# A change to a kernel

A Trainium2 kernel in raw Bass. Each change is traced through the code before it is run; then its result is given, and at the end why.

## The kernel

This version passes the check below. Parts that the changes do not touch are left out, as marked.

~~~python
from contextlib import ExitStack
import concourse.bass as bass
from concourse import mybir
F32 = mybir.dt.float32
F32R = mybir.dt.float32r
U8 = mybir.dt.uint8
I32 = mybir.dt.int32
ALU = mybir.AluOpType
ACT = mybir.ActivationFunctionType
AX = mybir.AxisListType
P = 128
MASKED = 2.0 ** 100
# ... lines 13 to 18 left out
def terms(a_hi, a_lo, b_hi, b_lo):
    return ((a_hi, b_hi), (a_lo, b_hi), (a_hi, b_lo))
def halves(bank):
    return bank.rearrange("p (a n) -> p a n", a=2)
# ... lines 23 to 28 left out
        self.half = sb(f"{name}_half", [P, n], I32)
        self.root = sb(f"{name}_root", [P, 3, n], F32)
        self.step = sem(f"{name}_step")
class Buffers:
    def __init__(self, sb, sem, i, KC, N, D):
        NT, DT = N // P, D // P
# ... lines 35 to 70 left out
def xattn_ffn_kernel(nc, a, out):
    B, N, D = a["x"].shape
    C = a["ctxT"].shape[1]
    KC = C // 2
    H = 16
    HD0 = D // H
    A1 = a["w_q"].shape[1]
    HD1 = A1 // H
    E, S, _ = a["slots"].shape
    HID = a["w1"].shape[2]
    NT = N // P
    DT = D // P
# ... lines 83 to 89 left out
    HT = HID // P
    HP = H // 2
    BH = B // 2
    assert N == 256 and D == 256 and S == P and HD0 == 16 and HD1 == 64 and B == 8 and HT == 8
    x1_dram = nc.dram_tensor("x1_dram", (B, P, NT, D), F32, kind="Internal").ap()
    slots_dram = nc.dram_tensor("slots_dram", (E, P, DT, B, S), F32, kind="Internal").ap()
    comb_dram = nc.dram_tensor("comb_dram", (B, P, E, N), F32, kind="Internal").ap()
    eo_dram = nc.dram_tensor("eo_dram", (E, P, B, D), F32, kind="Internal").ap()
    with ExitStack() as ctx:
        place = ExitStack()
        def sb(name, shape, dt):
            return place.enter_context(nc.sbuf_tensor(name, shape, dt))
        def sem(name):
            return ctx.enter_context(nc.semaphore(name))
# ... lines 104 to 110 left out
        u1 = Buffers(sb, sem, "_1", KC, N, D)
        slot_norm = Norm(sb, sem, "slot_norm", E)
# ... lines 113 to 116 left out
        wk0 = sb("wk0", [KC, 2, 2, 2 * D], F32R)
        wv0 = sb("wv0", [KC, 2, 2, D], F32R)
        wo0 = sb("wo0", [P, 2, G, D], F32R)
        snT = sb("snT", [P, 2, DT, M], F32R)
        rT_hi = sb("rT_hi", [P, DT, N], F32R)
        rT_lo = sb("rT_lo", [P, DT, N], F32R)
# ... lines 123 to 140 left out
        with ExitStack() as sub:
            raw0 = sub.enter_context(nc.sbuf_tensor("raw0", [P, 3584], F32))
            slot_raw = sub.enter_context(nc.sbuf_tensor("slot_raw", [P, E, D], F32))
        comb = sb("comb", [P, NT, M], F32)
        comb_stat = sb("comb_stat", [P, 3, NT], F32)
# ... lines 146 to 159 stand in the diff
        eo = sb("eo", [P, 2, 2, 2, D], F32)
        place.close()
# ... lines 162 to 174 stand in the diff
        x2 = sb("x2", [P, NT, D], F32)
        x2_bias = sb("x2_bias", [P, NT, D], F32)
        x2_res = sb("x2_res", [P, NT, D], F32)
        x3n = sb("x3n", [P, NT, D], F32)
        x3 = sb("x3", [P, NT, D], F32)
        b_out = sb("b_out_sb", [P, D], F32)
        mu = sb("mu_sb", [P, 2, 2, DT], F32)
        xs = sb("xs", [P, DT, N + 1], F32)
        gate = sb("gate", [P, NT, D], F32)
        scratch = sb("scratch", [P, 2, DT, N], F32)
        ka_hi = sb("ka_hi", [P, DT, N], F32R)
        ka_lo = sb("ka_lo", [P, DT, N], F32R)
        y_out = sb("y_out", [P, NT, D], F32)
        comb_s = sb("comb_s", [P, 2, E // 2, N], F32R)
        eo_s = sb("eo_s", [P, 2, E // 2, D], F32R)
        v1_hi = sb("v1_hi", [P, NT, A1], F32R)
        v1_lo = sb("v1_lo", [P, NT, A1], F32R)
        mixed = sb("mixed", [P, 2, DT, N], F32)
# ... lines 193 to 199 stand in the diff
        small_loaded = sem("small_loaded")
        consts_made = sem("consts_made")
        w0_hi = sem("w0_hi")
        w0_lo = sem("w0_lo")
# ... lines 204 to 222 left out
        sl_loaded = sem("sl_loaded")
        w1_loaded = sem("w1_loaded")
        w2_loaded = sem("w2_loaded")
        b_loaded = sem("b_loaded")
        e_hi = sem("e_hi")
        e_lo_dve = sem("e_lo_dve")
        e_lo_pool = sem("e_lo_pool")
        h_ready = sem("h_ready")
        gelu_done = sem("gelu_done")
        h_hi_made = sem("h_hi_made")
# ... lines 233 to 239 stand in the diff
        tables_loaded = sem("tables_loaded")
        tables_made = sem("tables_made")
        comb_loaded = sem("comb_loaded")
        eo_loaded = sem("eo_loaded")
# ... lines 244 to 261 left out
        block = ctx.enter_context(nc.Block())
        NU1 = H + PAIRS
        SPLIT_STEPS = (0, 1, 3, 4)
        HU = 2 * HT
        NSPLIT = 10
        def at(b, per, k):
            return b * per + max(k, 0)
        def end_part(engine, i):
            engine.drain().then_inc(part_done[i], 1)
            engine.wait_ge(part_done[i], 5)
# ... lines 272 to 277 left out
        def since(v):
            return max(v, 0) if isinstance(v, int) else v
        def pe_unit_transposes(pe, w, u, m):
            pe.wait_ge(w.norm_ready, since(u + 1))
            pe.wait_ge(w.prob_lo_ready, since(u - 1))
# ... lines 283 to 300 left out
        def act_unit_exp(act, w, u, m):
# ... lines 302 to 304 left out
            for q in range(2):
                last = nc.scalar.activation(w.ex[:, m, q, :], halves(ps_s[:, m % 2, :])[:, q, :], ACT.Exp,
                                            bias=w.neg_max[:, m, q:q + 1], accum_out=w.row_sum[:, m, q:q + 1])
# ... lines 308 to 322 left out
        def dve_lo(dst, full, hi):
            return nc.vector.tensor_tensor(dst, full, hi.bitcast(F32), ALU.subtract)
# ... lines 325 to 381 left out
        def base_of(uses, b):
# ... lines 383 to 385 left out
            for i in range(3):
                before, own, after = count(i, 1), count(i, 0), count(i, -1)
# ... lines 388 to 401 left out
        RAW = {"wq0": slice(0, 1024), "wk0": slice(1024, 2048), "wv0": slice(2048, 2560), "wo0": slice(2560, 3584)}
# ... lines 403 to 420 left out
        def part1_pe(pe):
# ... lines 422 to 436 left out
            def use_g(b, has, n):
# ... lines 438 to 450 left out
                elif kind in ("q", "k"):
                    if kind == "k":
                        pe.wait_ge(w.ctx_lo_made, b + off + 1)
                    wt, src_hi, src_lo = (wq0, w.xT_hi, w.xT_lo) if kind == "q" else (wk0, w.ctxT_hi, w.ctxT_lo)
                    for i2 in range(2):
                        cols = slice((2 * int(k) + i2) * P, (2 * int(k) + i2 + 1) * P)
                        prods = [p for c in range(2) for p in terms(wt[:, 0, c, cols], wt[:, 1, c, cols],
# ... lines 458 to 460 left out
                elif kind == "v":
                    cols = slice(int(k) * P, int(k) * P + P)
                    for t in range(NT):
                        tt = slice(t * P, t * P + P)
                        prods = [p for c in range(2) for p in terms(w.ctxT_hi[:, c, tt], w.ctxT_lo[:, c, tt],
# ... lines 466 to 468 left out
                elif kind == "logit":
                    t, half = int(k) % 2, int(k) // 2
                    tt, m = slice(t * P, t * P + P), slice(half * 512, half * 512 + 512)
                    prods = [p for c in range(DT) for p in terms(rT_hi[:, c, tt], rT_lo[:, c, tt],
# ... lines 473 to 500 left out
            def product(b, has, n):
# ... lines 502 to 524 left out
                else:
# ... lines 526 to 534 left out
                    for d in range(DT):
                        dd = slice(d * P, d * P + P)
                        prods = [p for t in range(NT) for p in terms(xr_hi[:, t, dd], xr_lo[:, t, dd],
# ... lines 538 to 560 left out
        def part1_act(act):
# ... lines 562 to 567 left out
            def copy_g(b, has, n):
# ... lines 569 to 594 left out
                elif kind == "logit":
                    t, half = int(k) % 2, int(k) // 2
# ... lines 597 to 660 left out
        def part1_dve(dve):
# ... lines 662 to 684 left out
            for i, (name, wt, kp, scale, loaded) in enumerate((("wq0", wq0, P, HD0 ** -0.5, wq0_loaded),
# ... lines 686 to 688 left out
                full = raw0[0:kp, RAW[name]]
                hi = wt[:, 0, :, :].rearrange("p c n -> p (c n)")
                lo = wt[:, 1, :, :].rearrange("p c n -> p (c n)")
# ... lines 692 to 831 left out
        def part1_sp(sp):
# ... lines 833 to 843 left out
            def move_half(b, batch, has, j):
# ... lines 845 to 849 left out
                for i in range(GH):
                    rows, hh = slice(RH * i, RH * i + RH), slice(2 * GH * j + i, 2 * GH * (j + 1), GH)
                    for dst, at_row, src in ((q_rows, 0, q_mix), (q_rows, RH, q_mix), (k_rows, 0, k_hi), (k_rows, RH, k_lo)):
                        sp.dma_start(dst[at_row:at_row + RH, hh, :].bitcast(F32), src[rows, gg, :].bitcast(F32)).then_inc(qk_moved[j], 16)
                sp.dma_start(k_rows[2 * RH:2 * RH + 1, 2 * GH * j:2 * GH * (j + 1), :].bitcast(F32),
                             mask_bias[0:1, batch, :].bitcast(F32).unsqueeze(1).to_broadcast([1, 2 * GH, N])).then_inc(qk_moved[j], 16)
            sp.wait_ge(mask_made, 1)
            def turn(b, has):
                if 1 in has:
                    sp.wait_ge(w.xn_made, b + 1)
                    sp.sem_inc(sp_passed, 1)
                    sp.dma_start(w.x_in[:, :, :], a["x"][b + 1, :, :].rearrange("(t p) d -> p t d", p=P)).then_inc(w.x_loaded, 16)
                    sp.wait_ge(w.ctx_lo_made, b + 1)
                    sp.sem_inc(sp_passed, 1)
# ... lines 864 to 867 left out
                if -1 in has:
                    sp.wait_ge(w.sum_taken, b)
                    sp.sem_inc(sp_passed, 1)
                    sp.dma_start(x1_dram[b - 1, :, :, :], x1[:, :, :]).then_inc(x1_stored, 16)
                if 0 in has:
                    sp.wait_ge(w.sum_taken, b)
                    sp.sem_inc(sp_passed, 1)
# ... lines 875 to 879 left out
        def split_pieces():
            def w1_piece(i):
                cols = slice(i * 2 * P, (i + 1) * 2 * P)
                return w1_raw[:, :, cols], w1_s[:, 0, :, cols], w1_s[:, 1, :, cols]
            def w2_piece(i):
                rows = slice(2 * i, 2 * i + 2)
                return w2_raw[:, rows, :], w2_s[:, 0, rows, :], w2_s[:, 1, rows, :]
            def sl_piece(i):
                cols = slice(i * 512, i * 512 + 512)
                return sl_raw[:, :, cols], sl_s[:, 0, :, cols], sl_s[:, 1, :, cols]
            pieces = [(sl_loaded, sl_piece(0))]
            for i in range(4):
                pieces += [(w1_loaded, w1_piece(i)), (w2_loaded, w2_piece(i))]
            return pieces + [(sl_loaded, sl_piece(1))]
# ... lines 894 to 1002 stand in the diff
               a["w_q"].rearrange("(c p) n -> p c n", c=2), HD1 ** -0.5),
              (wk1[:, :, :, :].rearrange("p s c n -> p s (c n)"), eo_flat, KC, 2,
               a["w_k"].rearrange("(c p) n -> p c n", c=2), 1.0),
              (wv1[:, :, :, :].rearrange("p s c n -> p s (c n)"), comb_flat, KC, 2,
               a["w_v"].rearrange("(c p) n -> p c n", c=2), 1.0),
              (wo1[:, :, :, :].rearrange("p s c n -> p s (c n)"), eo_flat, P, HP,
# ... lines 1009 to 1014 stand in the diff
            (11, 1): ("mix_k", -1, 1, 0), (12, 0): ("mix_r", -1, 0, 1), (12, 1): ("pair0", 1, 1, 1),
            (13, 1): ("v0", 1, 1, 1), (14, 0): ("mix_v", -1, 0, 1), (14, 1): ("pair1", 1, 1, 1),
            (15, 0): ("v1", 1, 1, 1)}
        def unit3(b, n):
            if isinstance(b, int) and ((b <= 0 and n < 0) or b < 0 or (b == B and n >= 0)):
                return None
            return b * H + n
        def pair_of(n):
            return ((n - 6) // 2, 0) if n >= 6 else ((n + H - 6) // 2, -1)
        def has_pair(b, off):
# ... lines 1025 to 1031 stand in the diff
                if use is None:
                    return
                name, off, _, by_act, by_dve = use
                pe.wait_ge(w.g_hi, by_act)
                pe.wait_ge(w.g_lo, by_dve)
                nb = b + off
                if name[:7] == "experts":
                    half = int(name[7])
                    pe.wait_ge(cs_lo, nb * PAIRS + 2 * half + 2)
                    pe.wait_ge(es_lo, nb * PAIRS + 2 * half + 2)
                    for t in range(NT):
                        tt = slice(t * P, t * P + P)
                        for e in range(E // 2):
                            for k, (l, r) in enumerate(terms(comb_s[:, 0, e, tt], comb_s[:, 1, e, tt],
                                                             eo_s[:, 0, e, :], eo_s[:, 1, e, :])):
                                last = nc.tensor.matmul(halves(ps_g)[:, t, :], l, r, start=e == 0 and k == 0,
                                                        stop=e == E // 2 - 1 and k == 2)
                elif name[0] == "v":
                    t, half = int(name[1]) % 2, int(name[1]) // 2
                    pe.wait_ge(w.ctx_lo_made, nb + 1)
                    tt, m = slice(t * P, t * P + P), slice(half * 512, half * 512 + 512)
                    prods = [p for c in range(2) for p in terms(w.ctxT_hi[:, c, tt], w.ctxT_lo[:, c, tt],
                                                                wv1[:, 0, c, m], wv1[:, 1, c, m])]
                    for k, (l, r) in enumerate(prods):
                        last = nc.tensor.matmul(ps_g, l, r, start=k == 0, stop=k == 5)
                elif name[:4] == "pair":
                    p = int(name[4])
                    pe.wait_ge(w.ctx_lo_made, nb + 1)
                    cols = slice(p * P, p * P + P)
                    for i, (wt, hi, lo) in enumerate(((wq1, w.xT_hi, w.xT_lo), (wk1, w.ctxT_hi, w.ctxT_lo))):
                        prods = [x for c in range(2) for x in terms(wt[:, 0, c, cols], wt[:, 1, c, cols],
# ... lines 1063 to 1071 left out
                elif name == "mix_k":
                    pe.wait_ge(mix_lo_made, nb + 1)
                    for m in range(DT):
                        mm = slice(m * P, m * P + P)
                        prods = [x for c in range(DT) for x in terms(wf[:, 0, 1, c, mm], wf[:, 1, 1, c, mm],
# ... lines 1077 to 1079 left out
                else:
                    if name == "mix_v":
                        pe.wait_ge(ka_lo_made, nb + 1)
                    i, hi, lo = (0, mix_hi[:, 0], mix_lo[:, 0]) if name == "mix_r" else (2, ka_hi, ka_lo)
                    for t in range(NT):
                        tt = slice(t * P, t * P + P)
                        prods = [x for c in range(DT) for x in terms(hi[:, c, tt], lo[:, c, tt],
# ... lines 1087 to 1090 left out
            def scores(b, has, n):
# ... lines 1092 to 1097 left out
                pe.wait_ge(w.exp_ready, since(unit3(b, n) - 1))
# ... lines 1099 to 1105 left out
            def product(b, has, n):
# ... lines 1107 to 1109 left out
                if h % 2 == 0:
                    pe.wait_ge(w.oT_lo_ready, since(nb * HP + p - 1))
# ... lines 1112 to 1115 left out
                cols = slice(p * P, p * P + P)
                prods = [x for k in range(NT) for x in terms(v1_hi[:, k, cols], v1_lo[:, k, cols],
                                                             w.prob_hi[:, n % 2, k, :], w.prob_lo[:, n % 2, k, :])]
                for k, (l, r) in enumerate(prods):
                    last = nc.tensor.matmul(halves(ps_o[:, p % 2, :])[:, h % 2, :], l, r, start=k == 0, stop=k == 5)
                last.then_inc(w.pv_done, 1)
            def turn(b, has):
                for n in range(H):
# ... lines 1124 to 1128 left out
                    if n % 2 == 1:
                        p, off = pair_of(n - 1)
                        if has_pair(b, off):
                            pe_out_proj(pe, w, b + off, p, HP, wo1)
                    if unit3(b, n - 4) is not None:
                        product(b, has, n - 4)
                    use_g(b, has, (n, 1))
# ... lines 1136 to 1145 stand in the diff
                    return
                name, off, number, _, _ = use
                nb = b + off
                act.wait_ge(w.g_ready, number + 1)
                if name[0] == "v":
                    t, half = int(name[1]) % 2, int(name[1]) // 2
                    act.wait_ge(w.pv_done, since(nb * H - (H // 2 if half == 0 else 0)))
                    nc.scalar.activation(v1_hi[:, t, half * 512:half * 512 + 512], ps_g, ACT.Copy).then_inc(w.g_hi, 1)
                elif name[:4] == "pair":
                    p = int(name[4])
                    act.wait_ge(w.scores_ready, since(nb * H + 2 * p - 2))
                    nc.scalar.activation(qk_hi[:, p % 2, :, :], halves(ps_g), ACT.Copy).then_inc(w.g_hi, 1)
                elif name == "xT":
                    nc.scalar.activation(w.xT_hi[:, :, :], halves(ps_g), ACT.Copy).then_inc(w.g_hi, 1)
                elif name == "shift":
                    act.wait_ge(mix_made, nb)
                    nc.scalar.activation(xs[:, :, 1:N + 1], halves(ps_g), ACT.Copy).then_inc(w.g_hi, 1)
# ... lines 1163 to 1165 left out
            def turn(b, has):
                for n in range(H):
# ... lines 1168 to 1170 left out
                    if n % 2 == 0:
                        p, off = pair_of(n)
                        if has_pair(b, off):
                            act.wait_ge(w.pv_done, (b + off) * H + 2 * p + 2)
                            act.wait_ge(w.oproj_done, since((b + off) * HP + p - 1))
# ... lines 1176 to 1182 left out
                    if n in SPLIT_STEPS and 1 in has:
                        c = SPLIT_STEPS.index(n)
                        ee, to = slice(2 * c, 2 * c + 2), slice(2 * (c % 2), 2 * (c % 2) + 2)
# ... lines 1186 to 1190 left out
                        nc.scalar.activation(comb_s[:, 0, to, :], comb_raw[:, ee, :], ACT.Copy).then_inc(cs_hi, 1)
                        act.wait_ge(eo_loaded, b * 16 + 32)
                        nc.scalar.activation(eo_s[:, 0, to, :], eo_raw[:, ee, :], ACT.Copy).then_inc(cs_hi, 1)
                    if n == 9 and -1 in has:
                        act.wait_ge(mix_made, b)
                        act.wait_ge(w.g_ready, base_of(USES3, b)[0])
                        nc.scalar.activation(mix_hi[:, :, :, :], mixed[:, :, :, :], ACT.Copy).then_inc(mix_hi_made, 1)
                    if n == 11 and 1 in has:
# ... lines 1199 to 1201 left out
                        nc.scalar.activation(w.ctxT_hi[:, :, :], w.ctxT[:, :, :], ACT.Copy).then_inc(w.ctx_hi_made, 1)
                    if n == 13 and -1 in has:
                        act.wait_ge(ksq_done, b)
                        nc.scalar.activation(ka_hi[:, :, :], scratch[:, 1, :, :], ACT.Copy).then_inc(ka_hi_made, 1)
# ... lines 1206 to 1208 left out
                if -1 in has:
                    act.wait_ge(out_made, b)
                    act.dma_start(out[b - 1, :, :].rearrange("(t p) d -> p t d", p=P), y_out[:, :, :]).then_inc(out_stored, 16)
            turns(act, turn)
# ... lines 1213 to 1223 stand in the diff
                nc.vector.tensor_scalar(mu[:, i, 1, :], mu[:, i, 0, :], -1.0, 1.0, ALU.mult, ALU.add).then_inc(tables_made, 1)
            def read_g(b, has, key):
                use = use_of(USES3, b, has, key)
                if use is None or not USES3[key][3]:
                    return
                name, off, number, by_act, _ = use
# ... lines 1230 to 1234 left out
                if name == "experts0":
                    dve.wait_ge(w.x_loaded, nb * 16 + 16)
                    dve.wait_ge(x2_made, nb)
                    nc.vector.tensor_tensor(x2_half[:, :, :], halves(ps_g), w.x_in[:, :, :], ALU.add).then_inc(w.g_lo, 1)
                elif name == "experts1":
                    dve.wait_ge(x2_biased, nb)
                    dve.wait_ge(w.g_lo, use_of(USES3, b, has, (1, 1))[4] + 1)
                    nc.vector.tensor_tensor(x2[:, :, :], halves(ps_g), x2_half[:, :, :], ALU.add).then_inc(w.g_lo, 1)
                elif name[0] == "v":
                    t, half = int(name[1]) % 2, int(name[1]) // 2
                    m = slice(half * 512, half * 512 + 512)
                    dve_lo(v1_lo[:, t, m], ps_g, v1_hi[:, t, m]).then_inc(w.g_lo, 1)
                elif name[:4] == "pair":
                    p = int(name[4])
                    dve_lo(qk_lo[:, p % 2, :, :], halves(ps_g), qk_hi[:, p % 2, :, :]).then_inc(w.g_lo, 1)
                elif name == "xT":
                    dve_lo(w.xT_lo[:, :, :], halves(ps_g), w.xT_hi[:, :, :]).then_inc(w.g_lo, 1)
                elif name == "mix_r":
                    dve.wait_ge(out_made, nb)
                    nc.vector.tensor_scalar(gate[:, :, :], halves(ps_g), -1.0, EXP_MAX, ALU.mult, ALU.min).then_inc(w.g_lo, 1)
                else:
                    dve.wait_ge(gate_step, nb * 2 + 2)
                    nc.vector.tensor_tensor(gate[:, :, :], halves(ps_g), gate[:, :, :], ALU.mult).then_inc(w.g_lo, 1)
            def turn(b, has):
                for n in range(H):
# ... lines 1260 to 1321 left out
                    if n == 12 and -1 in has:
                        dve.wait_ge(w.g_hi, use_of(USES3, b, has, (11, 1))[3] + 1)
                        nc.vector.tensor_tensor(scratch[:, 1, :, :], scratch[:, 0, :, :], scratch[:, 0, :, :],
                                                ALU.mult).then_inc(ksq_done, 1)
                    if n == 13 and -1 in has:
                        dve.wait_ge(gate_exp, b)
                        nc.vector.tensor_scalar(gate[:, :, :], gate[:, :, :], 1.0, None, ALU.add).then_inc(gate_step, 1)
# ... lines 1329 to 1331 left out
                    if n == 15 and -1 in has:
                        dve.wait_ge(w.g_lo, use_of(USES3, b, has, (14, 0))[4] + 1)
                        dve.wait_ge(out_stored, b * 16 - 16)
                        nc.vector.tensor_tensor(y_out[:, :, :], gate[:, :, :], x3[:, :, :], ALU.add).then_inc(out_made, 1)
            turns(dve, turn)
        def part3_pool(pool):
            w = u3
            pool.wait_ge(tables_loaded, 32)
            def turn(b, has):
                for n in range(H):
                    if unit3(b, n - 1) is not None:
                        pool_unit_norm(pool, w, unit3(b, n - 1), (n - 1) % 4)
                    if n in SPLIT_STEPS and 1 in has:
                        c = SPLIT_STEPS.index(n)
                        ee, to = slice(2 * c, 2 * c + 2), slice(2 * (c % 2), 2 * (c % 2) + 2)
                        pool.wait_ge(cs_hi, (b + 1) * 2 * PAIRS + 2 * c + 2)
                        nc.gpsimd.tensor_tensor(eo_s[:, 1, to, :], eo_raw[:, ee, :], eo_s[:, 0, to, :].bitcast(F32),
                                                ALU.subtract).then_inc(es_lo, 1)
                    if n == 1 and 0 in has:
                        pool.wait_ge(x2_made, b + 1)
                        pool.wait_ge(x2_moved, b)
                        nc.gpsimd.tensor_tensor(x2_bias[:, :, :], x2[:, :, :],
                                                b_out[:, :].unsqueeze(1).to_broadcast([P, NT, D]),
                                                ALU.add).then_inc(x2_biased, 1)
                    if n == 9 and -1 in has:
                        pool.wait_ge(mix_hi_made, b)
                        nc.gpsimd.tensor_tensor(mix_lo[:, :, :, :].rearrange("p i c n -> p (i c n)"),
                                                mixed[:, :, :, :].rearrange("p i c n -> p (i c n)"),
                                                mix_hi[:, :, :, :].rearrange("p i c n -> p (i c n)").bitcast(F32),
                                                ALU.subtract).then_inc(mix_lo_made, 1)
                    if n == 11 and 1 in has:
                        pool.wait_ge(w.ctx_hi_made, b + 2)
                        nc.gpsimd.tensor_tensor(w.ctxT_lo[:, :, :], w.ctxT[:, :, :], w.ctxT_hi[:, :, :].bitcast(F32),
                                                ALU.subtract).then_inc(w.ctx_lo_made, 1)
                    if n == 13 and -1 in has:
                        pool.wait_ge(ka_hi_made, b)
                        nc.gpsimd.tensor_tensor(ka_lo[:, :, :], scratch[:, 1, :, :], ka_hi[:, :, :].bitcast(F32),
                                                ALU.subtract).then_inc(ka_lo_made, 1)
# ... lines 1370 to 1383 stand in the diff
                    sp.sem_inc(sp_passed, 1)
                    sp.dma_start(w.x_in[:, :, :], x1_dram[b + 1, :, :, :]).then_inc(w.x_loaded, 16)
                    sp.wait_ge(cs_lo, (b + 1) * PAIRS)
                    sp.sem_inc(sp_passed, 1)
                    sp.dma_start(comb_raw[:, :, :], comb_dram[b + 1, :, :, :]).then_inc(comb_loaded, 16)
                    sp.wait_ge(es_lo, (b + 1) * PAIRS)
                    sp.sem_inc(sp_passed, 1)
                    sp.dma_start(eo_raw[:, :, :], eo_dram[:, :, b + 1, :].rearrange("e p d -> p e d")).then_inc(eo_loaded, 16)
                    sp.wait_ge(w.ctx_lo_made, b + 1)
                    sp.sem_inc(sp_passed, 1)
# ... lines 1394 to 1397 left out
        def _(pe):
            part1_pe(pe)
            end_part(pe, 0)
            part2_pe(pe)
# ... lines 1402 to 1404 left out
        def _(act):
            part1_act(act)
            end_part(act, 0)
            part2_act(act)
# ... lines 1409 to 1411 left out
        def _(dve):
# ... lines 1413 to 1418 left out
        def _(pool):
# ... lines 1420 to 1425 left out
        def _(sp):
# ... lines 1427 to 1431 left out
def kernel(**inputs):
# ... lines 1433 to 1444 left out
    b1 = i["L0_ffn_b1"]
# ... lines 1446 to 1479 left out
~~~

## The check

Each version is built for the chip and then run in the instruction-level simulator with its race detector on. The run must end, and the outputs must be finite and agree with the reference within bounds. A version can fail by a data race, a semaphore race, a deadlock, NaN or inf, wrong values, a read of memory that it has not written, or a refusal by the build. The simulator fills memory that was never written with NaN and refuses most reads of bytes that still belong to an earlier tile. The race detector takes semaphore waits and drains, with what follows from them, as order. Queue order serves between TensorE's matmuls and transposes, except in the row-tile case below; on another engine it does not order a compute instruction's write after an earlier compute instruction's read, whatever the distance. It also counts as data races, when nothing orders them, two engines on one PSUM bank and 32-partition quadrant, reads included; two matmuls from different row tiles of one tiling mode into one bank and quadrant; and two Pool instructions in which different Q7 cores both read or both write the same 16 partitions, the cores being counted from each operand's start partition. A wait on an engine's compute instruction covers its earlier compute instructions. Most reads of SBUF or PSUM bytes last written under another tensor's name are refused, padding included.

## Change 1, to the kernel above

~~~diff
--- before.py
+++ after.py
@@ -146,14 +146,23 @@
         combT = sb("combT", [P, E, N], F32)
         slot_out = sb("slot_out", [P, PAIRS, DT, N], F32)
         place.close()
+        def both(name, shape, dt):
+            return ctx.enter_context(nc.sbuf_tensor(name, shape, dt))
+        wq1 = both("wq1", [P, 2, DT, A1], F32R)
+        wk1 = both("wk1", [KC, 2, 2, A1], F32R)
+        wv1 = both("wv1", [KC, 2, 2, A1], F32R)
+        wo1 = both("wo1", [P, 2, HP, D], F32R)
+        wf = both("wf_sb", [P, 2, 3, DT, D], F32R)
+        comb_raw = both("comb_raw", [P, E, N], F32)
+        eo_raw = both("eo_raw", [P, E, D], F32)
         w1_raw = sb("w1_raw", [P, DT, HID], F32)
         w2_raw = sb("w2_raw", [P, HT, D], F32)
         sl_raw = sb("sl_raw", [P, DT, B * S], F32)
         w1_s = sb("w1_s", [P, 2, DT, HID], F32R)
         w2_s = sb("w2_s", [P, 2, HT, D], F32R)
         sl_s = sb("sl_s", [P, 2, DT, B * S], F32R)
-        b1_sb = sb("b1_sb", [P, HT], F32)
-        b2_sb = sb("b2_sb", [P, D], F32)
+        b1_sb = sb("b1_sb", [P, E, HT], F32)
+        b2_sb = sb("b2_sb", [P, E, D], F32)
         h_raw = sb("h_raw", [P, 2, 512], F32)
         h_hi = sb("h_hi", [P, 4, 512], F32R)
         h_lo = sb("h_lo", [P, 4, 512], F32R)
@@ -162,13 +171,6 @@
         u3 = Buffers(sb, sem, "_3", KC, N, D)
         x2_norm = Norm(sb, sem, "x2_norm", NT)
         x3_norm = Norm(sb, sem, "x3_norm", NT)
-        wq1 = sb("wq1", [P, 2, DT, A1], F32R)
-        wk1 = sb("wk1", [KC, 2, 2, A1], F32R)
-        wv1 = sb("wv1", [KC, 2, 2, A1], F32R)
-        wo1 = sb("wo1", [P, 2, HP, D], F32R)
-        wf = sb("wf_sb", [P, 2, 3, DT, D], F32R)
-        comb_raw = sb("comb_raw", [P, E, N], F32)
-        eo_raw = sb("eo_raw", [P, E, D], F32)
         qk_hi = sb("qk_hi", [P, 2, 2, N], F32R)
         qk_lo = sb("qk_lo", [P, 2, 2, N], F32R)
         x2_half = sb("x2_half", [P, NT, D], F32)
@@ -193,7 +195,7 @@
         mix_hi = sb("mix_hi", [P, 2, DT, N], F32R)
         mix_lo = sb("mix_lo", [P, 2, DT, N], F32R)
         place.close()
-        dve_passed, sp_passed = sem("dve_passed"), sem("sp_passed")
+        dve_passed, sp_passed, act_passed = sem("dve_passed"), sem("sp_passed"), sem("act_passed")
         part_done = [sem(f"part_done{i}") for i in range(2)]
         wq0_loaded, wk0_loaded, wv0_loaded, wo0_loaded = (sem(f"{n}0_loaded") for n in ("wq", "wk", "wv", "wo"))
         slots_loaded = sem("slots_loaded")
@@ -233,7 +235,7 @@
         h_lo_made = sem("h_lo_made")
         eo_part = sem("eo_part")
         eo_made = sem("eo_made")
-        eo_stored = sem("eo_stored")
+        eo_stored = [sem(f"eo_stored{i}") for i in range(2)]
         raw_loaded = [sem("raw_loaded0"), sem("raw_loaded1")]
         w3_hi = sem("w3_hi")
         w3_lo = sem("w3_lo")
@@ -894,109 +896,6 @@
         PIECES = split_pieces()
         h_banks = [ps_s[:, 0, :], ps_s[:, 1, :], ps_t[:, 0, :], ps_t[:, 1, :]]
         eo_banks = [ps_o, ps_yg]
-        def part2_pe(pe):
-            with pe.Fori(0, E) as e:
-                for n in range(HU + 2):
-                    if n < HU:
-                        half, hc = n // HT, n % HT
-                        if n == 0:
-                            pe.wait_ge(e_lo_dve, at(e, 2, 2))
-                        elif n < HT and n % 2 == 0:
-                            pe.wait_ge(e_lo_pool, at(e, 8, n))
-                        elif n == HT:
-                            pe.wait_ge(e_lo_pool, at(e, 8, 8))
-                        pe.wait_ge(gelu_done, at(e, HU, n - 3))
-                        cols, m = slice(hc * P, hc * P + P), slice(half * 512, half * 512 + 512)
-                        prods = [p for c in range(DT) for p in terms(w1_s[:, 0, c, cols], w1_s[:, 1, c, cols],
-                                                                     sl_s[:, 0, c, m], sl_s[:, 1, c, m])]
-                        for k, (l, r) in enumerate(prods):
-                            last = nc.tensor.matmul(h_banks[n % 4], l, r, start=k == 0, stop=k == 5)
-                        last.then_inc(h_ready, 1)
-                    if n >= 2:
-                        u = n - 2
-                        half, hc = u // HT, u % HT
-                        pe.wait_ge(h_lo_made, at(e, HU, u + 1))
-                        if hc % 2 == 0 and half == 0:
-                            pe.wait_ge(e_lo_pool, at(e, 8, hc + 1))
-                        if hc == 0:
-                            pe.wait_ge(eo_made, at(e, 4, 0))
-                        for i in range(BH):
-                            ss = slice(i * S, i * S + S)
-                            for k, (l, r) in enumerate(terms(h_hi[:, u % 4, ss], h_lo[:, u % 4, ss],
-                                                             w2_s[:, 0, hc, :], w2_s[:, 1, hc, :])):
-                                last = nc.tensor.matmul(halves(eo_banks[half][:, i // 2, :])[:, i % 2, :], l, r,
-                                                        start=hc == 0 and i % 2 == 0 and k == 0,
-                                                        stop=hc == HT - 1 and k == 2, skip_group_check=True)
-                        last.then_inc(eo_part, 1)
-        def part2_act(act):
-            def split_hi(e, i):
-                loaded, (full, hi, _) = PIECES[i]
-                act.wait_ge(loaded, at(e, 16, 16))
-                act.wait_ge(h_ready, at(e, HU, 0))
-                act.wait_ge(eo_part, at(e, HU, 0))
-                nc.scalar.activation(hi, full, ACT.Copy).then_inc(e_hi, 1)
-            with act.Fori(0, E) as e:
-                for i in range(3):
-                    split_hi(e, i)
-                for n in range(HU):
-                    if n == 0:
-                        act.wait_ge(b_loaded, at(e, 32, 32))
-                    act.wait_ge(h_ready, at(e, HU, n + 1))
-                    act.wait_ge(h_lo_made, at(e, HU, n - 1))
-                    nc.scalar.activation(h_raw[:, n % 2, :], h_banks[n % 4], ACT.Gelu,
-                                         bias=b1_sb[:, n % HT:n % HT + 1]).then_inc(gelu_done, 1)
-                    if n + 3 < NSPLIT:
-                        split_hi(e, n + 3)
-                for half in range(2):
-                    act.wait_ge(eo_made, at(e, 4, 2 * half + 2))
-                    act.dma_start(eo_dram_of(e)[:, half * BH:half * BH + BH, :],
-                                  eo[:, half, :, :, :].rearrange("p a i d -> p (a i) d")).then_inc(eo_stored, 16)
-            act.wait_ge(eo_stored, 16 * 2 * E)
-        def eo_dram_of(e):
-            return eo_dram[e, :, :, :]
-        def part2_dve(dve):
-            with dve.Fori(0, E) as e:
-                for i in range(2):
-                    _, (full, hi, lo) = PIECES[i]
-                    dve.wait_ge(e_hi, at(e, NSPLIT, i + 1))
-                    dve_lo(lo, full, hi).then_inc(e_lo_dve, 1)
-                for n in range(HU + 3):
-                    if n < HU:
-                        dve.wait_ge(gelu_done, at(e, HU, n + 1))
-                        dve.wait_ge(eo_part, at(e, HU, n - 3))
-                        nc.vector.tensor_copy(h_hi[:, n % 4, :], h_raw[:, n % 2, :]).then_inc(h_hi_made, 1)
-                        dve.wait_ge(h_hi_made, at(e, HU, n + 1))
-                        dve_lo(h_lo[:, n % 4, :], h_raw[:, n % 2, :], h_hi[:, n % 4, :]).then_inc(h_lo_made, 1)
-                    if n in (HT + 2, HU + 2):
-                        half = (n - 2) // HT - 1
-                        dve.wait_ge(eo_part, at(e, HU, HT * (half + 1)))
-                        dve.wait_ge(eo_stored, at(e, 32, 0))
-                        dve.wait_ge(b_loaded, at(e, 32, 32))
-                        for i in range(2):
-                            nc.vector.tensor_tensor(eo[:, half, i, :, :], halves(eo_banks[half][:, i, :]),
-                                                    b2_sb[:, :].unsqueeze(1).to_broadcast([P, 2, D]),
-                                                    ALU.add).then_inc(eo_made, 1)
-        def part2_pool(pool):
-            with pool.Fori(0, E) as e:
-                for i in range(2, NSPLIT):
-                    _, (full, hi, lo) = PIECES[i]
-                    pool.wait_ge(e_hi, at(e, NSPLIT, i + 1))
-                    nc.gpsimd.tensor_tensor(lo, full, hi.bitcast(F32), ALU.subtract).then_inc(e_lo_pool, 1)
-        def part2_sp(sp):
-            with sp.Fori(0, E) as e:
-                sp.wait_ge(e_lo_pool, at(e, 8, 0))
-                sp.sem_inc(sp_passed, 1)
-                sp.wait_ge(e_lo_dve, at(e, 2, 0))
-                sp.sem_inc(sp_passed, 1)
-                sp.dma_start(sl_raw[:, :, :], slots_dram[e, :, :, :, :].rearrange("p t b s -> p t (b s)")).then_inc(sl_loaded, 16)
-                sp.dma_start(w1_raw[:, :, :], a["w1"][e, :, :].rearrange("(c p) n -> p c n", p=P)).then_inc(w1_loaded, 16)
-                sp.dma_start(w2_raw[:, :, :], a["w2"][e, :, :].rearrange("(h p) n -> p h n", p=P)).then_inc(w2_loaded, 16)
-                sp.wait_ge(eo_made, at(e, 4, 0))
-                sp.sem_inc(sp_passed, 1)
-                sp.wait_ge(gelu_done, at(e, HU, 0))
-                sp.sem_inc(sp_passed, 1)
-                sp.dma_start(b1_sb[:, :], a["b1"][e, :, :]).then_inc(b_loaded, 16)
-                sp.dma_start(b2_sb[:, :], a["b2"][e, :].partition_broadcast(P)).then_inc(b_loaded, 16)
         comb_flat = comb_raw[:, :, :].rearrange("p e n -> p (e n)")
         eo_flat = eo_raw[:, :, :].rearrange("p e n -> p (e n)")
         W3 = ((wq1[:, :, :, :].rearrange("p s c n -> p s (c n)"), comb_flat, P, 2,
@@ -1009,6 +908,180 @@
                a["w_out"].rearrange("(c p) n -> p c n", c=HP), 1.0),
               (wf[:, :, :, :, :].rearrange("p s i c n -> p s (i c n)"), comb_flat, P, 6,
                a["wf"].rearrange("i (c p) n -> p (i c) n", c=2), 1.0))
+        W3_UNITS = tuple(range(3, 13))
+        def weight_piece(k):
+            wt, place_, kp, _, _, scale = W3[k // 2]
+            n = wt.shape[2] // 2
+            cols = slice((k % 2) * n, (k % 2) * n + n)
+            return wt[:, 0, cols], wt[:, 1, cols], place_[0:kp, cols], scale
+        def act_weight_hi(act, k):
+            hi, _, raw, scale = weight_piece(k)
+            act.wait_ge(raw_loaded[k // 2 % 2], 16 * (k // 4 + 1))
+            nc.scalar.activation(hi, raw, ACT.Copy, scale=scale).then_inc(w3_hi, 1)
+        def dve_weight_lo(dve, k):
+            hi, lo, raw, scale = weight_piece(k)
+            dve.wait_ge(w3_hi, k + 1)
+            nc.vector.scalar_tensor_tensor(lo, raw, scale, hi.bitcast(F32), ALU.mult, ALU.subtract).then_inc(w3_lo, 1)
+        def sp_weight(sp, i):
+            wt, place_, kp, chunks, src, _ = W3[i]
+            if i > 1:
+                sp.wait_ge(w3_lo, 2 * i - 2)
+            sp.dma_start(place_[0:kp, 0:wt.shape[2]].rearrange("p (c n) -> p c n", c=chunks), src).then_inc(raw_loaded[i % 2], 16)
+        EARLY = {12: 0, 13: 1, 14: 2}
+        def experts(engine, expert):
+            expert(0, True, True)
+            with engine.Fori(1, E - 1) as e:
+                expert(e, True, True)
+            expert(E - 1, True, False)
+            expert(E, False, False)
+        def part2_pe(pe):
+            def hidden(e, n):
+                half, hc = n // HT, n % HT
+                if n == 0:
+                    pe.wait_ge(e_lo_dve, e * 2 + 2)
+                elif n < HT and n % 2 == 0:
+                    pe.wait_ge(e_lo_pool, e * 8 + n)
+                elif n == HT:
+                    pe.wait_ge(e_lo_pool, e * 8 + 8)
+                pe.wait_ge(gelu_done, since(e * HU + n - 3))
+                cols, m = slice(hc * P, hc * P + P), slice(half * 512, half * 512 + 512)
+                prods = [p for c in range(DT) for p in terms(w1_s[:, 0, c, cols], w1_s[:, 1, c, cols],
+                                                             sl_s[:, 0, c, m], sl_s[:, 1, c, m])]
+                for k, (l, r) in enumerate(prods):
+                    last = nc.tensor.matmul(h_banks[n % 4], l, r, start=k == 0, stop=k == 5)
+                last.then_inc(h_ready, 1)
+            def output(e, u):
+                half, hc = u // HT, u % HT
+                pe.wait_ge(h_lo_made, e * HU + u + 1)
+                if hc % 2 == 0 and half == 0:
+                    pe.wait_ge(e_lo_pool, e * 8 + hc + 1)
+                if hc == 0:
+                    pe.wait_ge(eo_made, e * 4 + 2 * half - (2 if half else 2) if not isinstance(e, int) else max(e * 4 + 2 * half - 2, 0))
+                for i in range(BH):
+                    ss = slice(i * S, i * S + S)
+                    for k, (l, r) in enumerate(terms(h_hi[:, u % 4, ss], h_lo[:, u % 4, ss],
+                                                     w2_s[:, 0, hc, :], w2_s[:, 1, hc, :])):
+                        last = nc.tensor.matmul(halves(eo_banks[half][:, i // 2, :])[:, i % 2, :], l, r,
+                                                start=hc == 0 and i % 2 == 0 and k == 0,
+                                                stop=hc == HT - 1 and k == 2, skip_group_check=True)
+                last.then_inc(eo_part, 1)
+            def expert(e, own, following):
+                for n in range(HU if own else 2):
+                    if own:
+                        hidden(e, n)
+                    if n >= 2:
+                        output(e, n - 2)
+                    elif not isinstance(e, int) or e > 0:
+                        output(e - 1, n - 2 + HU)
+            experts(pe, expert)
+        def part2_act(act):
+            def split_hi(e, i):
+                loaded, (full, hi, _) = PIECES[i]
+                act.wait_ge(loaded, e * 16 + 16)
+                if i == 0:
+                    act.wait_ge(h_ready, since(e * HU - HT))
+                elif i == 1:
+                    act.wait_ge(h_ready, since(e * HU - HT + 2))
+                elif i == 2:
+                    act.wait_ge(eo_part, since(e * HU - HT + 2))
+                else:
+                    act.wait_ge(h_ready, e * HU)
+                    act.wait_ge(eo_part, e * HU)
+                nc.scalar.activation(hi, full, ACT.Copy).then_inc(e_hi, 1)
+            for i in range(3):
+                split_hi(0, i)
+            act.wait_ge(b_loaded, 32)
+            def expert(e, own, following):
+                for n in range(HU if own else 0):
+                    act.wait_ge(h_ready, e * HU + n + 1)
+                    act.wait_ge(h_lo_made, since(e * HU + n - 1))
+                    act.sem_inc(act_passed, 1)
+                    nc.scalar.activation(h_raw[:, n % 2, :], h_banks[n % 4], ACT.Gelu,
+                                         bias=b1_sb[:, e, n % HT:n % HT + 1]).then_inc(gelu_done, 1)
+                    if n + 3 < NSPLIT:
+                        split_hi(e, n + 3)
+                    if n in EARLY and following:
+                        split_hi(e + 1, EARLY[n])
+                    if n in W3_UNITS and not following:
+                        act_weight_hi(act, W3_UNITS.index(n))
+            experts(act, expert)
+        def part2_dve(dve):
+            def split_lo(e, i):
+                _, (full, hi, lo) = PIECES[i]
+                dve.wait_ge(e_hi, e * NSPLIT + i + 1)
+                dve_lo(lo, full, hi).then_inc(e_lo_dve, 1)
+            for i in range(2):
+                split_lo(0, i)
+            dve.wait_ge(b_loaded, 32)
+            def outputs(e, half):
+                dve.wait_ge(eo_part, e * HU + HT * (half + 1))
+                dve.wait_ge(eo_stored[half], e * 16)
+                for i in range(2):
+                    nc.vector.tensor_tensor(eo[:, half, i, :, :], halves(eo_banks[half][:, i, :]),
+                                            b2_sb[:, e, :].unsqueeze(1).to_broadcast([P, 2, D]),
+                                            ALU.add).then_inc(eo_made, 1)
+            def expert(e, own, following):
+                for n in range(HU if own else 3):
+                    if own:
+                        dve.wait_ge(gelu_done, e * HU + n + 1)
+                        dve.wait_ge(eo_part, since(e * HU + n - 3))
+                        nc.vector.tensor_copy(h_hi[:, n % 4, :], h_raw[:, n % 2, :]).then_inc(h_hi_made, 1)
+                        dve.wait_ge(h_hi_made, e * HU + n + 1)
+                        dve_lo(h_lo[:, n % 4, :], h_raw[:, n % 2, :], h_hi[:, n % 4, :]).then_inc(h_lo_made, 1)
+                    if n == HT + 2:
+                        outputs(e, 0)
+                    if n == 2 and (not isinstance(e, int) or e > 0):
+                        outputs(e - 1, 1)
+                    if n in EARLY and EARLY[n] < 2 and following:
+                        split_lo(e + 1, EARLY[n])
+                    if n in W3_UNITS and own and not following:
+                        dve_weight_lo(dve, W3_UNITS.index(n))
+            experts(dve, expert)
+        def part2_pool(pool):
+            def split_lo(e, i):
+                _, (full, hi, lo) = PIECES[i]
+                pool.wait_ge(e_hi, e * NSPLIT + i + 1)
+                nc.gpsimd.tensor_tensor(lo, full, hi.bitcast(F32), ALU.subtract).then_inc(e_lo_pool, 1)
+            split_lo(0, 2)
+            def expert(e, own, following):
+                for i in range(3, NSPLIT if own else 0):
+                    split_lo(e, i)
+                if following:
+                    split_lo(e + 1, 2)
+            experts(pool, expert)
+        def part2_sp(sp):
+            def load(e):
+                sp.wait_ge(e_lo_pool, e * 8)
+                sp.sem_inc(sp_passed, 1)
+                sp.wait_ge(e_lo_dve, e * 2)
+                sp.sem_inc(sp_passed, 1)
+                sp.dma_start(sl_raw[:, :, :], slots_dram[e, :, :, :, :].rearrange("p t b s -> p t (b s)")).then_inc(sl_loaded, 16)
+                sp.dma_start(w1_raw[:, :, :], a["w1"][e, :, :].rearrange("(c p) n -> p c n", p=P)).then_inc(w1_loaded, 16)
+                sp.dma_start(w2_raw[:, :, :], a["w2"][e, :, :].rearrange("(h p) n -> p h n", p=P)).then_inc(w2_loaded, 16)
+            def store(e, half):
+                sp.wait_ge(eo_made, e * 4 + 2 * half + 2)
+                sp.sem_inc(sp_passed, 1)
+                sp.dma_start(eo_dram[e, :, half * BH:half * BH + BH, :],
+                             eo[:, half, :, :, :].rearrange("p a i d -> p (a i) d")).then_inc(eo_stored[half], 16)
+            load(0)
+            sp.dma_start(b1_sb[:, :, :], a["b1"].rearrange("e p h -> p e h")).then_inc(b_loaded, 16)
+            sp.dma_start(b2_sb[:, :, :].rearrange("p e d -> p (e d)"),
+                         a["b2"].rearrange("e d -> (e d)").partition_broadcast(P)).then_inc(b_loaded, 16)
+            sp_weight(sp, 0)
+            sp_weight(sp, 1)
+            def expert(e, own, following):
+                if not isinstance(e, int) or e > 0:
+                    store(e - 1, 1)
+                if following:
+                    load(e + 1)
+                if own and not following:
+                    for i in range(2, len(W3)):
+                        sp_weight(sp, i)
+                if own:
+                    store(e, 0)
+            experts(sp, expert)
+            sp.wait_ge(eo_stored[0], 16 * E)
+            sp.wait_ge(eo_stored[1], 16 * E)
         USES3 = {(2 * p - 4, 1): (f"pair{p}", 0, 1, 1) for p in range(2, HP)} | {
             (1, 1): ("experts0", 1, 0, 1), (3, 1): ("v2", 0, 1, 1), (5, 1): ("experts1", 1, 0, 1),
             (7, 1): ("shift", -1, 1, 0), (9, 1): ("v3", 0, 1, 1), (11, 0): ("xT", 1, 1, 1),
@@ -1025,7 +1098,7 @@
             return not isinstance(b, int) or 0 <= b + off < B
         def part3_pe(pe):
             w = u3
-            pe.wait_ge(w3_lo, len(W3))
+            pe.wait_ge(w3_lo, 2 * len(W3))
             pe.wait_ge(tables_made, 3)
             def use_g(b, has, key):
                 use = use_of(USES3, b, has, key)
@@ -1136,10 +1209,6 @@
             turns(pe, turn)
         def part3_act(act):
             w = u3
-            for i, (wt, place_, kp, _, _, scale) in enumerate(W3):
-                n = wt.shape[2]
-                act.wait_ge(raw_loaded[i % 2], 16 * (i // 2 + 1))
-                nc.scalar.activation(wt[:, 0, :], place_[0:kp, 0:n], ACT.Copy, scale=scale).then_inc(w3_hi, 1)
             def copy_g(b, has, key):
                 use = use_of(USES3, b, has, key)
                 if use is None or not USES3[key][2]:
@@ -1213,11 +1282,6 @@
             act.wait_ge(out_stored, 16 * B)
         def part3_dve(dve):
             w = u3
-            for i, (wt, place_, kp, _, _, scale) in enumerate(W3):
-                n = wt.shape[2]
-                dve.wait_ge(w3_hi, i + 1)
-                nc.vector.scalar_tensor_tensor(wt[:, 1, :], place_[0:kp, 0:n], scale, wt[:, 0, :].bitcast(F32),
-                                               ALU.mult, ALU.subtract).then_inc(w3_lo, 1)
             dve.wait_ge(tables_loaded, 32)
             nc.vector.memset(xs[:, :, 0:1], 0.0).then_inc(tables_made, 1)
             for i in range(2):
@@ -1370,14 +1434,8 @@
             turns(pool, turn)
         def part3_sp(sp):
             w = u3
-            for i, (_, place_, kp, chunks, src, _) in enumerate(W3):
-                n = W3[i][0].shape[2]
-                if i > 1:
-                    sp.wait_ge(w3_lo, i - 1)
-                sp.dma_start(place_[0:kp, 0:n].rearrange("p (c n) -> p c n", c=chunks), src).then_inc(raw_loaded[i % 2], 16)
             sp.dma_start(mu[:, :, 0, :], a["mu"]).then_inc(tables_loaded, 16)
             sp.dma_start(b_out[:, :], a["b_out"].partition_broadcast(P)).then_inc(tables_loaded, 16)
-            sp.wait_ge(w3_lo, len(W3))
             def turn(b, has):
                 if 1 in has:
                     sp.wait_ge(x2_made, b + 1)
~~~

### Trace

1. The hunks, in order.
 - Allocation: `wq1`, `wk1`, `wv1`, `wo1`, `wf`, `comb_raw`, `eo_raw` move onto `ctx`, so they live through parts 2 and 3. `b1_sb` and `b2_sb` gain an E dim.
 - Semaphores: `act_passed` is added and `eo_stored` becomes a pair.
 - Part 2 is rewritten on five engines: peeled experts 0, 7, 8 around `Fori(1, E - 1)`; outputs delayed across experts; pieces 0 to 2 split early; weight splits in expert 7; stores moved from ACT to SP.
 - Part 3: the PE wait becomes `2 * len(W3)`; the ACT, DVE and SP weight loops go, with SP's `w3_lo` wait.

2. Space, taking E=8, HID=1024, A1=1024.
 - Kept: 4·16384 + 12288 + 2·8192 = 94208 bytes.
 - Part 2: raws 24576, splits 49152, b1 256, b2 8192, h_raw 4096, h_hi and h_lo 16384, eo 8192, giving 110848. Sum 205056.
 - The Trainium skill gives about 208 KiB usable, so about 7,800 bytes remain for lines 104 to 110, which are left out.
 - Could those lines exceed that? Part 3 bounds them. Its printed tensors after the weights are qk 8192, x2_half 2048, five x tensors 10240, b_out 1024, mu 32, xs 2056, gate 2048, scratch 4096, ka 4096, y_out 2048, comb_s and eo_s 16384, v1 16384, mixed, mix_hi and mix_lo 12288: 80936. With 94208 that is 175144, leaving about 37,700 for u3, norms and the permanent tensors.
 - u3 needs x_in 2048, xT 4096, ctxT with halves 6144, ex 8192 and prob 8192 (28672), plus the tensors behind `xn_made` and `oT_lo_ready`, about 4096 more. The permanent share is then about 4,900 at most, below about 7,800. Part 3 passes before the change, so part 2 appears to fit.

3. Expert indices. `expert(0)`, the loop 1..6, `expert(7, True, False)`, `expert(8, False, False)`. PE in expert 8 runs `output(7, 14)` and `output(7, 15)`, DVE `outputs(7, 1)`, SP `store(7, 1)`. All 16 units of each expert are covered.

4. Hidden banks. With G = 16e+n, bank n%4 was last used by G-4; the wait is gelu_done ≥ G-3, exactly that unit read. At e=1, n=0 the threshold is 13, unit 12, bank 0. `h_raw[G%2]` waits h_lo_made ≥ G-1, unit G-2 finished. `h_hi[G%4]` waits eo_part ≥ G-3, unit G-4 consumed. At e=7, n=15: 124, and unit 123 is the last user. Closed.

5. Output banks. `output` at hc=0 waits eo_made ≥ 4e-2 for ps_o and 4e for ps_yg. Expert e-1 reaches 4e-2 after half 0 and 4e after half 1. For e=0 `max` gives 0 both times. Can DVE read ps_yg during PE's half-0 writes? Those target ps_o, another bank. Closed.

6. Early splits overwrite operands still in use?
 - Piece 0 of e+1 overwrites sl_s 0:512, read by units 0 to 7; wait h_ready ≥ 16(e+1)-8 = 16e+8.
 - Piece 1 overwrites w1_s columns of hc 0 and 1, read by units 0, 1, 8, 9; wait 16e+10.
 - Piece 2 overwrites w2_s rows 0 and 1, read by outputs 0, 1, 8, 9; eo_part ≥ 16e+10.
 - The other pieces wait for h_ready and eo_part ≥ 16e. Writers of the low halves wait on `e_hi`, so they inherit this order.

7. Piece counts. Pool handles 2..9, eight per expert; piece i gives 8e+i-1. PE n=2 needs w1 piece 3, count 8e+2, which is its wait; n=4 needs piece 5, 8e+4; half 1 needs 8e+8; w2 at hc=2 is piece 4, 8e+3. `e_hi` order is 3..9 at n=0..6, then 0, 1, 2 of the next expert at n=12..14, matching e·10+i+1.

8. Raw reload. `load(e+1)` waits e_lo_pool ≥ 8(e+1) and e_lo_dve ≥ 2(e+1), every reader of the raws of e, ACT's reads having come before each low half. The same waits separate successive DMA increments on `sl_loaded`, so no partial count mixes.

9. Can it lock? ACT at expert e, n=0 needs eo_part ≥ 16e in `split_hi(e, 3)`. PE gives this after hidden 0, output 14, hidden 1, output 15. Hidden 0 and 1 need only the early pieces and gelu_done up to 16e-2; output 15 needs h_lo_made 16e. None depends on this ACT split. At n=12 ACT needs `load(e+1)`; SP first needs `store(e-1, 1)`, eo_made 4e, made by DVE at n=2 from eo_part 16e. `store(e, 0)` follows the load. DVE at n=12 waits for an ACT split whose gelu precedes it. No cycle.

10. Stores. `outputs(e, half)` waits eo_stored[half] ≥ 16e, the stores of all earlier experts. At e=7 half 0 needs 112; SP stored (6,0) at the end of expert 6. `store(e, half)` waits 4e+2·half+2, both adds. Final waits are 128 each, before part 3 reads eo_dram. Separate semaphores keep one increment in flight on each. Closed.

11. Weight splitting. Ten pieces k=0..9 at n=3..12. ACT waits raw_loaded[0] ≥ 16 for k=0,1; 32 for 4,5; 48 for 8,9; raw_loaded[1] ≥ 16 for 2,3 and 32 for 6,7. SP loads i=2,3,4 after w3_lo ≥ 2,4,6, the previous user of each buffer finished. Piece 5, giving 6, is at DVE n=8; ACT first needs i=4 at n=11. SP runs these before `store(7, 0)`, which nobody in expert 7 waits for except the last SP wait. Column halves are 1024, and 768 for wf; both stages cover 0:n. PE's wait of 10 matches.

12. The removed part-3 SP wait guarded `comb_raw` and `eo_raw`. The weight readers now finish in part 2; `end_part` drains each engine and waits for five before part 3 issues. The lines of the second call are left out, but the first is printed in the same form. The part-2 weight DMAs over part-1 bytes likewise follow the first `end_part`.

13. Biases. `a["b1"][e, :, :]` filled [P, HT], so `e p h -> p e h` fills [P, E, HT]; b2 flattened gives 2048 values broadcast. Both consumers wait b_loaded ≥ 32, both DMAs. Values are right.

14. New operand form: `b1_sb[:, e, n % HT:n % HT + 1]` as an ACT pointer bias and `b2_sb[:, e, :]` on DVE, with e a loop register. The Trainium skill speaks of register-held start offsets but does not say whether an activation's bias pointer may be one. The alignment is 4 bytes and the steps legal. `act.sem_inc(act_passed, 1)` only separates the waits from this instruction and nobody waits on it; the waits still precede the activation in ACT's queue. This stays a builder uncertainty, not a printed fault.

15. Weighing: every reuse distance and count closes, and no wait cycle appears. The riskiest access is the early `split_hi(e + 1, 1)` over w1_s, closed by `act.wait_ge(h_ready, since(e * HU - HT + 2))`. Remaining risk is the register-indexed bias and the unseen permanent tensors. The forecast is a pass.

Verdict before the run: it passes the check (chance of passing: 77 in 100).

### Result

The version passed the check.

## Why change 1 passed

A near version deadlocked:

~~~text
DeadlockException: Deadlock detected!
simulate(): machine quiescent with 42 timeline(s) still parked — deadlock:
  core 0 I-10291: parked on SemWait { wait: SyncWait { sync_type: semaphore, id: 151, ant_name: Some("part_done1"), wait_mode: sem_ge_imm, wait_value: Some(5), wait_reg: None }, receive_overhead_ns: 8 }
  core 0 I-10796: parked on SemWait { wait: SyncWait { sync_type: semaphore, id: 193, ant_name: Some("eo_made"), wait_mode: sem_ge_imm, wait_value: Some(30), wait_reg: None }, receive_overhead_ns: 0 }
[cut]
~~~

From that version to this one:

~~~diff
--- before.py
+++ after.py
@@ -909,5 +909,5 @@
               (wf[:, :, :, :, :].rearrange("p s i c n -> p s (i c n)"), comb_flat, P, 6,
                a["wf"].rearrange("i (c p) n -> p (i c) n", c=2), 1.0))
-        W3_UNITS = tuple(range(5, 15))
+        W3_UNITS = tuple(range(3, 13))
         def weight_piece(k):
             wt, place_, kp, _, _, scale = W3[k // 2]
@@ -1075,9 +1075,9 @@
                 if following:
                     load(e + 1)
-                if own:
-                    store(e, 0)
                 if own and not following:
                     for i in range(2, len(W3)):
                         sp_weight(sp, i)
+                if own:
+                    store(e, 0)
             experts(sp, expert)
             sp.wait_ge(eo_stored[0], 16 * E)
~~~

The easiest place to break was expert 7 on SP, where the loads for weights 2 to 4 and `store(7, 0)` share one in-order stream. `for i in range(2, len(W3)):` with `sp_weight(sp, i)` now stands before `store(e, 0)`.

The near version put the store first and used `W3_UNITS = tuple(range(5, 15))`. Its message shows a wait parked on `eo_made` at 30. That equals 7·4 + 2, the value `store(7, 0)` needs. DVE reaches 30 only in `outputs(7, 0)`, at n = 10. Before that, at n = 9, it takes weight piece 4 and waits for `w3_hi` ≥ 5. ACT's piece 4 waits for `raw_loaded[0]` ≥ 32, the load i = 2, which SP would issue only after the store. The ring is SP, DVE, ACT, SP. The other printed wait, `part_done1` ≥ 5, is likely an engine that had finished part 2. The ACT and DVE waits are cut from the message; they follow from the code.

In the passing order the loads need `w3_lo` ≥ 2, 4 and 6. DVE gives 6 at n = 8 without `store(7, 0)`. The store then waits for 30 from n = 10, and nothing in expert 7's DVE or ACT work waits for that store.

By the printed waits, the SP reorder alone opens the ring; the unit shift alone would leave it closed, with piece 4 at n = 7 (not run).

The trace in hindsight. The forecast was right. Step 11 decided it: it found SP's loads before `store(7, 0)`, piece 5 at n = 8 and the need for i = 4 at n = 11, all of which recount correctly. Step 9 closed the cross-expert waits.



Step 2's space bound used guessed shapes for tensors inside `Buffers`, and step 12 rested on left-out lines for the second `end_part`. Step 14 left the register-indexed bias open. The result settles that the build accepts the space and the operand form; it settles neither for a chip.

To carry over. When new loads and a store share one engine's in-order stream, follow each wait placed ahead of the loads to the unit that satisfies it, and check that no engine needs one of those loads before reaching that unit.
